# A change to a kernel

A Trainium2 kernel in Tile for eight cores. Each change is traced through the code before it is run; then its result is given, and at the end why.

## The inputs

From the reference program:

~~~python
kernel_name = 'mk_prb_d1_jaxref_r8_db2e30'
~~~

The reference program's inputs, by name, type and shape, before any split over the cores:

~~~text
L0_attn_x: bfloat16 [32, 256, 128]
L0_attn_ln1_g: bfloat16 [128]
L0_attn_ln1_b: bfloat16 [128]
L0_attn_ln2_g: bfloat16 [128]
L0_attn_ln2_b: bfloat16 [128]
L0_attn_rms_in_w: bfloat16 [128]
L0_attn_Wq: bfloat16 [128, 128]
L0_attn_Wk: bfloat16 [128, 128]
L0_attn_Wv: bfloat16 [128, 256]
L0_attn_conv_q_w: bfloat16 [128, 4]
L0_attn_conv_k_w: bfloat16 [128, 4]
L0_attn_conv_v_w: bfloat16 [256, 4]
L0_attn_Wa: bfloat16 [128, 4]
L0_attn_dt_bias: bfloat16 [4]
L0_attn_A_log: bfloat16 [4]
L0_attn_Wb: bfloat16 [128, 4]
L0_attn_Wg: bfloat16 [128, 256]
L0_attn_o_norm_w: bfloat16 [64]
L0_attn_Wo: bfloat16 [256, 128]
L0_attn_W2: bfloat16 [128, 128]
L0_attn_b2: bfloat16 [128]
L0_ffn_shared_up: bfloat16 [2, 64, 128]
L0_ffn_shared_down: bfloat16 [2, 128, 64]
L0_ffn_routed_up: bfloat16 [16, 64, 128]
L0_ffn_routed_down: bfloat16 [16, 128, 64]
L0_ffn_router_w: bfloat16 [16, 128]
~~~

## The kernel

This version passes the check below.

~~~python
import numpy as np
import ml_dtypes
import concourse.bass as bass
import concourse.tile as tile
from concourse import mybir
from concourse.kernels.custom_comms.mesh import tile_mesh_allgather_device
BF = mybir.dt.bfloat16
F32 = mybir.dt.float32
I32 = mybir.dt.int32
ALU = mybir.AluOpType
ACT = mybir.ActivationFunctionType
AX = mybir.AxisListType
PSUM = bass.MemoryType.PSUM
DRAM = bass.MemoryType.DRAM
LEVELS = (1, 2, 4, 8, 16, 32)
def input_shard_spec():
    return {"L0_attn_x": (("core_a", "core_b", "hbm"), None, None)}
def _consts():
    p = np.arange(128)
    q = np.arange(128)
    parts = {}
    parts["ident"] = np.eye(128)
    same = (p[:, None] // 64) == (q[None, :] // 64)
    parts["msj"] = same & (p[:, None] > q[None, :])
    parts["mcum"] = same & (p[:, None] <= q[None, :])
    i64 = np.arange(64)
    parts["mle"] = (p[:, None] % 64) <= i64[None, :]
    parts["neg"] = np.where(same & (q[None, :] >= p[:, None]), 0.0, -30000.0)
    parts["i64"] = (p[:, None] % 64) == i64[None, :]
    parts["i32"] = (p[:, None] % 32) == np.arange(32)[None, :]
    parts["chunk"] = (p[:, None] // 64) == np.arange(2)[None, :]
    lv = []
    for m in LEVELS:
        blk = np.arange(32) // m
        i = p % 64
        ok = ((i[:, None] // (2 * m)) == blk[None, :]) & ((i[:, None] % (2 * m)) >= m)
        diag = i[:, None] == (blk * 2 * m + np.arange(32) % m)[None, :]
        lv.append(np.where(ok, -1.0, 0.0) + diag)
    parts["lmask"] = np.concatenate(lv, 1)
    offs, cols, o = {}, [], 0
    for k, v in parts.items():
        offs[k] = (o, v.shape[1])
        cols.append(v.astype(np.float64))
        o += v.shape[1]
    return np.concatenate(cols, 1).astype(ml_dtypes.bfloat16), offs
def kernel(tc, ins, outs):
    import contextlib
    nc = tc.nc
    V, S, G, T, SY = nc.vector, nc.scalar, nc.gpsimd, nc.tensor, nc.sync
    carr, coff = _consts()
    cdram = nc.inline_tensor(carr, name="own_consts")
    low = np.tile((15 - np.arange(16)).astype(np.int32)[None, :], (128, 1))
    ldram = nc.inline_tensor(low, name="own_low")
    edram = nc.inline_tensor(np.tile(np.eye(128), (1, 8)).astype(ml_dtypes.bfloat16), name="own_eye")
    I = {k[3:]: v for k, v in ins.items()}
    NT = 8
    HV = (0, 1)
    es = contextlib.ExitStack()
    with es:
        cp = es.enter_context(tc.tile_pool(name="cp", bufs=1))
        dr = es.enter_context(tc.tile_pool(name="dr", bufs=1, space=DRAM))
        pp = [es.enter_context(tc.tile_pool(name="pp%d" % f, bufs=2, space=PSUM)) for f in HV]
        px = [es.enter_context(tc.tile_pool(name="px%d" % f, bufs=1, space=PSUM)) for f in HV]
        pf = es.enter_context(tc.tile_pool(name="pf", bufs=2, space=PSUM))
        def sb(shape, dt=BF, name=None, tag=None):
            return cp.tile(shape, dt, name=name, tag=tag or name)
        def two(shape, dt=BF, name=None):
            return [sb(shape, dt, name=name + str(f)) for f in HV]
        def dps(f, dt=F32, n=512):
            return pp[f].tile([128, n], dt, name="dps%d" % f, tag="dps%d" % f)
        def xps(f):
            return px[f].tile([128, 512], F32, name="xps%d" % f, tag="xps%d" % f)
        def fps(dt=F32, n=512):
            return pf.tile([128, n], dt, name="fps", tag="fps")
        def rsqrt(v, y, tmp, out=None):
            V.tensor_scalar(y.bitcast(I32), v.bitcast(I32), 1, None, ALU.logical_shift_right)
            V.tensor_scalar(y.bitcast(I32), y.bitcast(I32), -1.0, float(0x5F3759DF), ALU.mult, ALU.add)
            for it in range(2):
                V.tensor_tensor(tmp, y, y, ALU.mult)
                V.scalar_tensor_tensor(tmp, tmp, -0.5, v, ALU.mult, ALU.mult)
                V.scalar_tensor_tensor(y if out is None or it == 0 else out, tmp, 1.5, y, ALU.add, ALU.mult)
        x = two([128, 4, 128], name="x")
        xin = I["attn_x"][:, :, :].flatten_outer_dims().rearrange("(n p) d -> p n d", p=128)
        for f in HV:
            SY.dma_start(out=x[f][:], in_=xin[:, 4 * f:4 * f + 4, :])
        cst = sb([128, carr.shape[1]], name="cst")
        S.dma_start(out=cst[:], in_=cdram[:, :])
        C = {k: cst[:, o:o + n] for k, (o, n) in coff.items()}
        ident = C["ident"]
        def row_bcast(src, n, name, eng, dt=BF):
            t = sb([128, n], dt, name=name)
            eng.dma_start(out=t[:], in_=src[:].unsqueeze(0).to_broadcast([128, n]))
            return t
        g4 = sb([128, 4, 128], name="g4")
        SY.dma_start(out=g4[:], in_=I["attn_ln1_g"][:].unsqueeze(0).unsqueeze(0).to_broadcast([128, 4, 128]))
        b4 = sb([128, 4, 128], name="b4")
        S.dma_start(out=b4[:], in_=I["attn_ln1_b"][:].unsqueeze(0).unsqueeze(0).to_broadcast([128, 4, 128]))
        wqkv = sb([128, 512], name="wqkv")
        cw = sb([128, 512, 4], name="cw")
        rmsw = sb([128, 1], name="rmsw")
        SY.dma_start(out=rmsw[:], in_=I["attn_rms_in_w"][:].unsqueeze(1))
        for nm, a, b in (("q", 0, 128), ("k", 128, 256), ("v", 256, 512)):
            SY.dma_start(out=wqkv[:, a:b], in_=I["attn_W" + nm][:, :])
            src = I["attn_conv_%s_w" % nm][:, :].rearrange("c k -> (c k)")
            S.dma_start(out=cw[:, a:b, :].rearrange("p c k -> p (c k)"),
                        in_=src.unsqueeze(0).to_broadcast([128, (b - a) * 4]))
        wgab = sb([128, 264], name="wgab")
        SY.dma_start(out=wgab[:, 256:260], in_=I["attn_Wa"][:, :])
        SY.dma_start(out=wgab[:, 260:264], in_=I["attn_Wb"][:, :])
        dtb = row_bcast(I["attn_dt_bias"], 4, "dtb", SY)
        alog = row_bcast(I["attn_A_log"], 4, "alog", SY)
        SY.dma_start(out=wgab[:, 0:256], in_=I["attn_Wg"][:, :])
        rw = sb([16, 128], name="rw")
        SY.dma_start(out=rw[:], in_=I["ffn_router_w"][:, :])
        lowc = sb([128, 16], I32, name="lowc")
        SY.dma_start(out=lowc[:], in_=ldram[:, :])
        upn = sb([128, 9, 128], name="upn")
        SY.dma_start(out=upn[:, 0, :], in_=I["ffn_shared_up"][:, :, :].rearrange("s e h -> (s e) h"))
        SY.dma_start(out=upn[:, 1:9, :], in_=I["ffn_routed_up"][:, :, :].rearrange("(a b) e h -> (b e) a h", b=2))
        dnn = sb([128, 18, 64], name="dnn")
        SY.dma_start(out=dnn[:, 0:2, :], in_=I["ffn_shared_down"][:, :, :].rearrange("s h e -> h s e"))
        SY.dma_start(out=dnn[:, 2:18, :], in_=I["ffn_routed_down"][:, :, :].rearrange("s h e -> h s e"))
        wo = sb([128, 2, 128], name="wo")
        SY.dma_start(out=wo[:], in_=I["attn_Wo"][:, :].rearrange("(a p) d -> p a d", p=128))
        w2 = sb([128, 128], name="w2")
        SY.dma_start(out=w2[:], in_=I["attn_W2"][:, :])
        onw = sb([128, 1], name="onw")
        SY.dma_start(out=onw[0:64, :], in_=I["attn_o_norm_w"][:].unsqueeze(1))
        SY.dma_start(out=onw[64:128, :], in_=I["attn_o_norm_w"][:].unsqueeze(1))
        g2 = sb([128, 1], name="g2")
        SY.dma_start(out=g2[:], in_=I["attn_ln2_g"][:].unsqueeze(1))
        lb2 = sb([128, 1], name="lb2")
        SY.dma_start(out=lb2[:], in_=I["attn_ln2_b"][:].unsqueeze(1))
        b2 = sb([1, 128], name="b2")
        SY.dma_start(out=b2[:], in_=I["attn_b2"][:].unsqueeze(0))
        zero = sb([128, 512], name="zero")
        V.memset(zero[:].bitcast(F32), 0.0)
        warm = fps()
        for _ in range(36):
            T.matmul(warm[:], zero[:, 0:128], zero[:], start=True, stop=True)
        hT = two([128, 2, 259], name="hT")
        for f in HV:
            G.memset(hT[f][:, :, 0:3], 0.0)
        ones = sb([1, 128], name="ones")
        G.memset(ones[:], 1.0)
        dtb8 = sb([128, 8], F32, name="dtb8")
        G.memset(dtb8[:], 0.0)
        TT = [two([128, 2, 4, 128], name="TT%d_" % h) for h in range(4)]
        XB = [[two([128, 4, 128], name="X%d_%d_" % (k, h)) for h in range(4)] for k in range(2)]
        eye4 = edram[:, 0:512].rearrange("p (a i) -> p a i", a=4)
        for k in range(3):
            for f in HV:
                for h in range(4):
                    SY.dma_start(out=TT[h][f][:, 0] if k == 0 else XB[k - 1][h][f][:], in_=eye4)
        rms32 = sb([128, 1], F32, name="rms32")
        G.tensor_copy(rms32[:], rmsw[:])
        wtap = sb([128, 4, 512], name="wtap")
        for i in range(4):
            G.tensor_tensor(wtap[:, i, :], wqkv[:], cw[:, :, i], ALU.mult)
        G.tensor_copy(dtb8[:, 0:4], dtb[:])
        G.tensor_scalar(wgab[:, 260:264], wgab[:, 260:264], -1.0, None, ALU.mult)
        al = sb([128, 4], F32, name="al")
        xn = two([128, 4, 128], name="xn")
        xnT = two([128, 4, 128], name="xnT")
        qkv = two([128, 4, 512], name="qkv")
        gs = two([128, 2, 512], name="gs")
        g_all = sb([128, 8, 4], name="g_bf")
        g_bf = [g_all[:, 0:4, :], g_all[:, 4:8, :]]
        sb_all = sb([128, 8, 4], F32, name="sbeta")
        sbeta = [sb_all[:, 0:4, :], sb_all[:, 4:8, :]]
        eG = two([128, 40], F32, name="eG")
        last = [None, None, None, None]
        def htile(n, off=3):
            c = (n % 2) * 128 + off
            return hT[n // 4][:, (n % 4) // 2, c:c + 128]
        def norms(f):
            st = sb([128, 4, 6], F32, name="st%d" % f)
            mv = sb([128, 4, 2], F32, name="mv%d" % f)
            for n in range(4):
                V.bn_stats(out=st[:, n, :], in_=x[f][:, n, :])
            for n in range(4):
                V.bn_aggr(out=mv[:, n, :], in_=st[:, n, :])
            va = sb([128, 2, 4], F32, name="va%d" % f)
            s12 = sb([128, 2, 4], F32, name="s12%d" % f)
            ta = sb([128, 2, 4], F32, name="ta%d" % f)
            V.tensor_scalar(va[:, 0, :], mv[:, :, 1], 1e-5, None, ALU.add)
            V.tensor_scalar(va[:, 1, :], mv[:, :, 1], 1.0 + 1e-5, 1e-10, ALU.mult, ALU.add)
            rsqrt(va[:], s12[:], ta[:])
            h0 = sb([128, 4, 128], name="u%d" % f)
            h1 = sb([128, 4, 128], name="h1%d" % f)
            hsq = sb([128, 128], name="hsq%d" % f)
            rr = sb([128, 4], F32, name="rr%d" % f)
            for n in range(4):
                V.tensor_scalar(h0[:, n, :], x[f][:, n, :], mv[:, n, 0:1], s12[:, 1, n:n + 1], ALU.subtract, ALU.mult)
            V.tensor_tensor(h0[:], h0[:], g4[:], ALU.mult)
            V.tensor_tensor(h1[:], h0[:], b4[:], ALU.add)
            for n in range(4):
                S.activation(hsq[:], h1[:, n, :], ACT.Square, accum_out=rr[:, n:n + 1])
            V.tensor_scalar(rr[:], rr[:], 1.0 / 128, 1e-6, ALU.mult, ALU.add)
            r = sb([128, 4], F32, name="r%d" % f)
            tb_ = sb([128, 4], F32, name="tb%d" % f)
            rsqrt(rr[:], r[:], tb_[:])
            ps = dps(f, BF, 512)
            for n in range(4):
                h1_last = V.tensor_scalar(h1[:, n, :], h1[:, n, :], r[:, n:n + 1], None, ALU.mult)
                T.transpose(ps[:, n * 128:(n + 1) * 128], h1[:, n, :], ident)
            S.activation(hT[f][:, :, 3:259], ps[:].rearrange("p (b t) -> p b t", b=2), ACT.Copy, scale=rms32[:])
            if f == 1:
                S.activation(al[:], alog[:], ACT.Exp)
            nm = sb([128, 4], F32, name="nm%d" % f)
            V.scalar_tensor_tensor(nm[:], mv[:, :, 0], -1.0, s12[:, 0, :], ALU.mult, ALU.mult)
            return nm, s12, h1_last
        def xnorm(f, nm, s12):
            for n in range(4):
                S.activation(xn[f][:, n, :], x[f][:, n, :], ACT.Identity, bias=nm[:, n:n + 1], scale=s12[:, 0, n:n + 1])
            ps = fps(BF, 512)
            for n in range(4):
                T.transpose(ps[:, n * 128:(n + 1) * 128], xn[f][:, n, :], ident)
            S.activation(xnT[f][:].rearrange("p n t -> p (n t)"), ps[:], ACT.Copy)
        D = [two([128, 512], name="D%d_" % h) for h in range(4)]
        ab = xps(0)
        zs = {k: sb([128, 8, 8], F32, name="z_" + k) for k in ("z", "a", "w", "y", "e", "d")}
        def gates():
            z, za, w1, y0, ey, dn = (zs[k] for k in ("z", "a", "w", "y", "e", "d"))
            for n in range(8):
                T.matmul(ab[:, n * 8:(n + 1) * 8], htile(n), wgab[:, 256:264], start=True, stop=True)
            V.tensor_tensor(z[:], ab[:, 0:64].rearrange("p (n k) -> p n k", n=8), dtb8[:].unsqueeze(1).to_broadcast([128, 8, 8]), ALU.add)
            V.scalar_tensor_tensor(za[:], z[:], -1.0, z[:], ALU.mult, ALU.max)
            S.activation(za[:], za[:], ACT.Exp, scale=-1.0)
            V.tensor_scalar(w1[:], za[:], 2.0, None, ALU.add)
            V.reciprocal(w1[:], w1[:])
            V.scalar_tensor_tensor(y0[:], za[:], 2.0, w1[:], ALU.mult, ALU.mult)
            e = S.activation(ey[:], y0[:], ACT.Exp)
            V.scalar_tensor_tensor(dn[:], za[:], 1.0, ey[:], ALU.add, ALU.add)
            V.scalar_tensor_tensor(ey[:], za[:], 1.0, ey[:], ALU.add, ALU.subtract)
            V.reciprocal(dn[:], dn[:])
            V.scalar_tensor_tensor(ey[:], ey[:], 2.0, dn[:], ALU.mult, ALU.mult)
            V.scalar_tensor_tensor(ey[:], za[:], 0.02, ey[:], ALU.is_ge, ALU.mult)
            V.tensor_tensor(y0[:], y0[:], ey[:], ALU.add)
            V.scalar_tensor_tensor(z[:], z[:], 0.0, y0[:], ALU.max, ALU.add)
            V.scalar_tensor_tensor(g_all[:], z[:, :, 0:4], -1.0, al[:].unsqueeze(1).to_broadcast([128, 8, 4]), ALU.mult, ALU.mult)
            return e
        def decay(f):
            gflat = g_bf[f].rearrange("p n h -> p (n h)")
            cg = dps(f)
            T.matmul(cg[:, 0:16], C["mcum"], gflat, start=True, stop=True)
            T.matmul(cg[:, 16:32], C["msj"], gflat, start=True, stop=True)
            S.activation(eG[f][:, 0:32], cg[:, 0:32], ACT.Exp)
            rhsD = [sb([128, 4, 64], name="rhsD%d_%d" % (h, f)) for h in range(4)]
            for h in range(4):
                (G if h % 2 else V).tensor_tensor(
                    rhsD[h][:], C["mle"].unsqueeze(1).to_broadcast([128, 4, 64]),
                    g_bf[f][:, :, h:h + 1].to_broadcast([128, 4, 64]), ALU.mult)
            for h in range(4):
                ps = dps(f)
                T.matmul(ps[:], C["msj"], rhsD[h][:].unsqueeze(2).to_broadcast([128, 4, 2, 64]), start=True, stop=False)
                T.matmul(ps[:], ident, C["neg"].unsqueeze(1).to_broadcast([128, 4, 128]), start=False, stop=True)
                S.activation(D[h][f][:], ps[:], ACT.Exp)
        ediag = two([128, 8, 32], F32, name="ediag")
        def chunk_decay(f):
            gflat = g_bf[f].rearrange("p n h -> p (n h)")
            gexp = sb([128, 16, 32], name="gexp%d" % f)
            G.tensor_copy(gexp[:], gflat.unsqueeze(2).to_broadcast([128, 16, 32]))
            cg = dps(f)
            for n in range(4):
                T.matmul(cg[:, 2 * n:2 + 2 * n], gexp[:, 4 * n:4 * n + 4, :].rearrange("p h k -> p (h k)"), C["chunk"], start=True, stop=True)
            last[f] = S.activation(eG[f][:, 32:40], cg[:, 0:8], ACT.Exp)
            G.tensor_tensor(ediag[f][:], eG[f][:, 32:40].unsqueeze(2).to_broadcast([128, 8, 32]),
                            C["i32"].unsqueeze(1).to_broadcast([128, 8, 32]), ALU.mult)
        def silu2(dst, ps):
            last[3] = S.activation(dst, ps[:], ACT.Silu)
        def project(f):
            for n in range(4):
                ps = dps(f)
                for i in range(4):
                    T.matmul(ps[:], htile(4 * f + n, i), wtap[:, i, :], start=(i == 0), stop=(i == 3))
                silu2(qkv[f][:, n, :], ps)
        def gate_proj(f):
            for a in range(2):
                ps = fps()
                T.matmul(ps[:], wgab[:, a * 128:(a + 1) * 128], hT[f][:, :, 3:259], start=True, stop=True)
                silu2(gs[f][:, a, :], ps)
        kn = two([128, 4, 128], name="kn")
        qn = two([128, 4, 128], name="qn")
        qg = two([128, 4, 128], name="qg")
        kT = two([128, 4, 128], name="kT")
        qT_ = two([128, 4, 128], name="qT_")
        R = two([128, 4, 4, 96], name="R")
        PK = two([128, 4, 4, 192], name="PK")
        Lb = [two([128, 4, 128], name="Lb%d_" % h) for h in range(4)]
        def l2(f):
            qsq = sb([128, 4, 256], name="qsq%d" % f, tag="sq%d" % f)
            V.tensor_tensor(qsq[:], qkv[f][:, :, 0:256], qkv[f][:, :, 0:256], ALU.mult)
            ss = sb([128, 4, 8], F32, name="ss%d" % f)
            V.tensor_reduce(ss[:], qsq[:].rearrange("p n (h d) -> p n h d", d=32), axis=AX.X, op=ALU.add)
            V.tensor_scalar(ss[:], ss[:], 1e-6, None, ALU.add)
            rs = sb([128, 4, 8], F32, name="rs%d" % f)
            tr = sb([128, 4, 8], F32, name="tr%d" % f)
            rsqrt(ss[:], rs[:], tr[:])
            cq = sb([128, 4, 4], F32, name="cq%d" % f)
            V.tensor_scalar(cq[:], rs[:, :, 0:4], 32.0 ** -0.5, None, ALU.mult)
            return cq, rs
        def hv(t, a):
            return t[:, :, a:a + 128].rearrange("p n (h d) -> p n h d", d=32)
        def hb(c, d=32):
            return c.unsqueeze(3).to_broadcast([128, 4, 4, d])
        def scale(f, cq, rs):
            eGi = eG[f][:, 0:16].rearrange("p (n h) -> p n h", n=4)
            eGd = eG[f][:, 16:32].rearrange("p (n h) -> p n h", n=4)
            ck = sb([128, 4, 4], F32, name="ck%d" % f)
            V.tensor_tensor(ck[:], rs[:, :, 4:8], sbeta[f], ALU.mult)
            kn_last = V.tensor_tensor(hv(kn[f], 0), hv(qkv[f], 128), hb(ck[:]), ALU.mult)
            ps = dps(f, BF, 512)
            for n in range(4):
                T.transpose(ps[:, n * 128:(n + 1) * 128], kn[f][:, n, :], ident)
            S.activation(kT[f][:].rearrange("p n t -> p (n t)"), ps[:], ACT.Copy)
            ckd = sb([128, 4, 4], F32, name="ckd%d" % f)
            V.tensor_tensor(ckd[:], ck[:], eGd, ALU.mult)
            ckd2 = sb([128, 2, 4, 4], F32, name="ckd2%d" % f)
            V.tensor_tensor(ckd2[:].rearrange("p c n h -> p c (n h)"),
                            ckd[:].rearrange("p n h -> p (n h)").unsqueeze(1).to_broadcast([128, 2, 16]),
                            C["chunk"].unsqueeze(2).to_broadcast([128, 2, 16]), ALU.mult)
            ckg = sb([128, 4, 4], F32, name="ckg%d" % f)
            V.scalar_tensor_tensor(ckg[:], ck[:], -1.0, eGi, ALU.mult, ALU.mult)
            cqg = sb([128, 4, 4], F32, name="cqg%d" % f)
            V.tensor_tensor(cqg[:], cq[:], eGi, ALU.mult)
            G.tensor_tensor(hv(qn[f], 0), hv(qkv[f], 0), hb(cq[:]), ALU.mult)
            G.tensor_tensor(R[f][:, :, :, 0:32].rearrange("p h n d -> p n h d"), hv(qkv[f], 128), hb(ckg[:]), ALU.mult)
            G.tensor_tensor(R[f][:, :, :, 32:96].rearrange("p h n d -> p n h d"),
                            qkv[f][:, :, 256:512].rearrange("p n (h d) -> p n h d", d=64), hb(sbeta[f], 64), ALU.mult)
            G.tensor_tensor(hv(qg[f], 0), hv(qkv[f], 0), hb(cqg[:]), ALU.mult)
            for c in range(2):
                G.tensor_tensor(PK[f][:, :, :, 128 + 32 * c:160 + 32 * c].rearrange("p h n d -> p n h d"),
                                hv(qkv[f], 128), hb(ckd2[:, c]), ALU.mult)
            return kn_last
        def q_transpose(f):
            ps = dps(f, BF, 512)
            for n in range(4):
                T.transpose(ps[:, n * 128:(n + 1) * 128], qn[f][:, n, :], ident)
            S.activation(qT_[f][:].rearrange("p n t -> p (n t)"), ps[:], ACT.Copy)
        def kq(f, h, which):
            r = slice(32 * h, 32 * h + 32)
            ps = dps(f)
            for n in range(4):
                T.matmul(ps[:, n * 128:(n + 1) * 128], kT[f][r, n, :], (qT_ if which else kT)[f][r, n, :],
                         start=(n == 0), stop=True, skip_group_check=True, tile_position=(32 * h, 0))
            dst = PK[f][:, h, :, 0:128] if which else Lb[h][f][:]
            V.tensor_tensor(dst, ps[:].rearrange("p (n i) -> p n i", n=4),
                            D[h][f][:].rearrange("p (n i) -> p n i", n=4), ALU.mult)
            if not which:
                G.affine_select(out=dst, in_=dst, pattern=[[0, 4], [-1, 128]], compare_op=ALU.not_equal, fill=1.0, base=0, channel_multiplier=1)
        gB = sb([128, 8, 1024], name="gB")
        def router():
            ps = fps()
            rps = fps(BF, 1024)
            T.transpose(rps[:, 0:16], rw[:], ident[0:16, 0:16])
            rwT = sb([128, 16], name="rwT")
            V.tensor_copy(rwT[:], rps[:, 0:16])
            for n in range(NT):
                T.matmul(ps[:, n * 16:(n + 1) * 16], xnT[n // 4][:, n % 4, :], rwT[:], start=True, stop=True)
            lg = ps[:, 0:128].rearrange("p (n r) -> p n r", n=NT)
            mx = sb([128, NT], F32, name="mx")
            V.tensor_reduce(mx[:], lg, axis=AX.X, op=ALU.max)
            ee = sb([128, NT, 16], F32, name="ee")
            V.tensor_tensor(ee[:], lg, mx[:].unsqueeze(2).to_broadcast([128, NT, 16]), ALU.subtract)
            last[2] = S.activation(ee[:], ee[:], ACT.Exp)
            es_ = sb([128, NT], F32, name="es")
            V.tensor_reduce(es_[:], ee[:], axis=AX.X, op=ALU.add)
            V.reciprocal(es_[:], es_[:])
            eu = sb([128, NT, 16], F32, name="eu")
            V.tensor_scalar(eu[:].bitcast(I32), ee[:].bitcast(I32), -16, None, ALU.bitwise_and)
            V.tensor_tensor(eu[:].bitcast(I32), eu[:].bitcast(I32), lowc[:].unsqueeze(1).to_broadcast([128, NT, 16]), ALU.bitwise_or)
            m8 = sb([128, NT, 8], F32, name="m8")
            for n in range(NT):
                V.max(m8[:, n, :], eu[:, n, :])
            V.tensor_tensor(eu[:], eu[:], m8[:, :, 3:4].to_broadcast([128, NT, 16]), ALU.is_ge)
            V.tensor_tensor(ee[:], ee[:], eu[:], ALU.mult)
            gt = sb([128, NT, 16], name="gt")
            V.tensor_tensor(gt[:], ee[:], es_[:].unsqueeze(2).to_broadcast([128, NT, 16]), ALU.mult)
            gps = fps(BF, 1024)
            for n in range(NT):
                T.transpose(gps[0:16, n * 128:(n + 1) * 128], gt[:, n, :], ident)
            gT = sb([16, 1024], name="gT")
            V.tensor_copy(gT[:], gps[0:16, :])
            gdr = dr.tile([16, 1024], BF, name="gdr")
            SY.dma_start(out=gdr[:], in_=gT[:])
            gview = gdr[:].rearrange("(a b) t -> b a t", b=2)
            for e in range(2):
                SY.dma_start(out=gB[e * 64:(e + 1) * 64, :, :],
                             in_=gview[e].unsqueeze(0).to_broadcast([64, 8, 1024]))
        def cols(t, m, second):
            v = t.rearrange("p n (b s j) -> p (n b) s j", s=2, j=m)
            return v[:, :, 1 if second else 0, :]
        def level(lv, f, h, xp):
            m = LEVELS[lv]
            nb = 32 // m
            lm = C["lmask"][:, lv * 32:(lv + 1) * 32].rearrange("p (b j) -> p b j", j=m)
            end = m == 32
            tt = TT[h][f]
            X = tt[:, 0] if lv == 0 else XB[lv % 2][h][f][:]
            ps = xp[:, (h % 2) * 256:(h % 2) * 256 + 256]
            for n in range(4):
                src = ident.unsqueeze(1) if lv == 0 else tt[:, 0, n:n + 1, :]
                T.matmul(ps[:, n * 64:(n + 1) * 64], Lb[h][f][:, n, :], cols(src, m, False),
                         start=True, stop=True, skip_group_check=True)
            yield
            xf = cols(X, m, False)
            V.tensor_tensor(xf.rearrange("p (g b) j -> p g b j", b=nb),
                            ps.rearrange("p (g b j) -> p g b j", b=nb, j=m),
                            lm.unsqueeze(1).to_broadcast([128, 8, nb, m]), ALU.mult)
            if lv == 0:
                ps = dps(f, BF, 512)
                for n in range(4):
                    T.transpose(ps[:, n * 128:(n + 1) * 128], X[:, n, :], ident)
                S.activation(tt[:, 1].rearrange("p n i -> p (n i)"), ps[:], ACT.Copy)
                return
            ps = dps(f)
            for n in range(4):
                if not end:
                    T.matmul(ps[:, n * 64:(n + 1) * 64], tt[:, 1, n, :], cols(X[:, n:n + 1, :], m, False),
                             start=True, stop=True, skip_group_check=True)
                T.matmul(ps[:, 256 + n * 64:256 + (n + 1) * 64], X[:, n, :], cols(tt[:, 1, n:n + 1, :], m, True),
                         start=True, stop=True, skip_group_check=True)
            if end:
                S.activation(cols(tt[:, 1], m, True), ps[:, 256:512].rearrange("p (n j) -> p n j", j=m), ACT.Copy)
            else:
                base = tt[:].rearrange("p a n i -> p (a n i)")
                sel = bass.AP(base.tensor, base.offset, [list(base.ap[0]), [512 + m, 2], [2 * m, 8 * nb], [1, m]])
                S.activation(sel, ps[:].rearrange("p (a n j) -> p a n j", a=2, j=m), ACT.Copy)
            if 1 <= lv < 4:
                G.tensor_copy(xf.rearrange("p (g b) j -> p g b j", b=2 * nb),
                              cols(ident.unsqueeze(1), m, False).unsqueeze(1).to_broadcast([128, 4, 2 * nb, m]))
        def levels():
            for lv in range(6):
                for u in range(2):
                    for f in HV:
                        xp = xps(f)
                        run(level(lv, f, 2 * u, xp), level(lv, f, 2 * u + 1, xp))
                for f in HV:
                    if lv == 1:
                        q_transpose(f)
                    if lv in (2, 3):
                        for h in (2 * lv - 4, 2 * lv - 3):
                            kq(f, h, 1)
        Z = [sb([128, 4, 512], name="Z%d" % f, tag="qkv%d" % f)[:].rearrange("p a b -> p (a b)")[:, 0:1536].rearrange("p (h n d) -> p h n d", h=4, n=4) for f in HV]
        qT = two([128, 4, 128], name="qT")
        AT = two([128, 4, 2, 32], name="AT")
        Sb = two([128, 2, 3, 64], name="Sb")
        og = two([128, 2, 4, 128], name="og")
        osq = [sb([128, 2, 4, 128], name="osq%d" % f, tag="sq%d" % f) for f in HV]
        x1 = two([128, 4, 128], F32, name="x1")
        every_ = {}
        def back(f, n0, K):
            nt, tl = slice(n0, n0 + K), "%d_%d" % (f, n0)
            ns = range(n0, n0 + K)
            nb = K // 2
            hs = 4 // K
            for h0 in range(0, 4, hs):
                ps = dps(f)
                for h in range(h0, h0 + hs):
                    for n in ns:
                        o = ((h - h0) * K + n - n0) * 96
                        T.matmul(ps[:, o:o + 96], TT[h][f][:, 1, n, :], R[f][:, h, n, :],
                                 start=(o == 0), stop=True, skip_group_check=True)
                S.activation(Z[f][:, h0:h0 + hs, nt, :].rearrange("p h n d -> p h (n d)"),
                             ps[:, 0:384].rearrange("p (h d) -> p h d", h=hs), ACT.Copy)
            yield
            pB = xps(f)
            first = True
            for c, cn in ((0, ns), (1, ns[::2])):
                for k, n in enumerate(cn):
                    o = c * 64 * K + k * 64
                    for h in range(4):
                        T.matmul(pB[32 * h:32 * h + 32, o:o + 64], PK[f][:, h, n, 128 + 32 * c:160 + 32 * c], Z[f][:, h, n, 32:96],
                                 start=first, stop=True, skip_group_check=True, tile_position=(0, 32 * h))
                    first = False
            for m0 in range(n0, n0 + K, 2):
                ps = dps(f)
                for k in range(2):
                    n = m0 + k
                    T.matmul(ps[:, k * 192:k * 192 + 128], qg[f][:, n, :], ident, start=(k == 0), stop=False, skip_group_check=True)
                    for h in range(4):
                        T.matmul(ps[32 * h:32 * h + 32, k * 192:(k + 1) * 192], Z[f][:, h, n, 0:32], PK[f][:, h, n, :],
                                 start=False, stop=True, skip_group_check=True, tile_position=(0, 32 * h))
                pv = ps[:, 0:384].rearrange("p (n d) -> p n d", d=192)
                V.tensor_tensor(AT[f][:, m0:m0 + 2].rearrange("p n c d -> p n (c d)"), pv[:, :, 128:192],
                                ediag[f][:, 2 * m0:2 * m0 + 4, :].rearrange("p (n c) d -> p n (c d)", c=2), ALU.add)
                S.activation(qT[f][:, m0:m0 + 2, :], pv[:, :, 0:128], ACT.Copy)
            yield
            b0 = n0 // 2
            bs = slice(b0, b0 + nb)
            B0 = pB[:, 0:64 * K].rearrange("p (b s v) -> p b s v", s=2, v=64)
            B1 = pB[:, 64 * K:64 * K + 64 * nb].rearrange("p (b v) -> p b v", v=64)
            V.tensor_copy(Sb[f][:, bs, 0, :], B0[:, :, 0, :])
            for j, dst in ((1, B1), (2, B0[:, :, 1, :])):
                for b in range(nb):
                    for h in range(4):
                        r = slice(32 * h, 32 * h + 32)
                        n = n0 + 2 * b
                        a = AT[f][r, n, 1, :] if j == 1 else AT[f][r, n + 1, 0, :]
                        T.matmul(dst[r, b, :], a, Sb[f][r, b0 + b, j - 1, :], start=False, stop=True,
                                 skip_group_check=True, tile_position=(32 * h, 32 * h))
                V.tensor_copy(Sb[f][:, bs, j, :], dst)
                yield
            for hh in range(2):
                ps = dps(f)
                for k in range(2):
                    h = 2 * hh + k
                    for n in ns:
                        o = (n - n0) * 128
                        T.matmul(ps[64 * k:64 * k + 64, o:o + 128], Z[f][:, h, n, 32:96], PK[f][:, h, n, 0:128],
                                 start=(n == n0), stop=False, skip_group_check=True, tile_position=(0, 64 * k))
                for j in (1, 2, 3):
                    for b in range(nb):
                        for k in range(2):
                            h = 2 * hh + k
                            r = slice(32 * h, 32 * h + 32)
                            n, c = n0 + 2 * b + j // 2, j % 2
                            o = (n - n0) * 128 + c * 64
                            T.matmul(ps[64 * k:64 * k + 64, o:o + 64], Sb[f][r, b0 + b, j - 1, :],
                                     qT[f][r, n, c * 64:c * 64 + 64], start=False, stop=True, skip_group_check=True,
                                     tile_position=(32 * h, 64 * k))
                S.activation(osq[f][:, hh, nt, :].rearrange("p n t -> p (n t)"), ps[:, 0:128 * K], ACT.Square)
                V.tensor_tensor(og[f][:, hh, nt, :].rearrange("p n t -> p (n t)"), ps[:, 0:128 * K], gs[f][:, hh, 128 * n0:128 * (n0 + K)], ALU.mult)
            yield
            ps = dps(f)
            for n in ns:
                for hh in range(2):
                    o = (n - n0) * 4 + hh * 2
                    T.matmul(ps[:, o:o + 2], osq[f][:, hh, n, :], C["chunk"], start=True, stop=True)
            so = sb([128, 4 * K], F32, name="so" + tl)
            V.tensor_scalar(so[:], ps[:, 0:4 * K], 1.0 / 64, 1e-6, ALU.mult, ALU.add)
            ro = sb([128, 4 * K], F32, name="ro" + tl)
            rt = sb([128, 4 * K], F32, name="rt" + tl)
            rob = sb([128, 4 * K], name="rob" + tl)
            rsqrt(so[:], ro[:], rt[:], rob[:])
            yield
            for hh in range(2):
                ps = dps(f)
                for n in ns:
                    for k in range(2):
                        o = (n - n0) * 4 + hh * 2 + k
                        T.matmul(ps[64 * k:64 * k + 64, (n - n0) * 128:(n - n0 + 1) * 128],
                                 rob[:, o:o + 1].to_broadcast([128, 64]), ident, start=True, stop=True)
                ogv = og[f][:, hh, nt, :].rearrange("p n t -> p (n t)")
                V.tensor_tensor(ogv, ogv, ps[:, 0:128 * K], ALU.mult)
            yield
            xv = x1[f]
            W = 128 * K
            ps = dps(f)
            for n in ns:
                for hh in range(2):
                    o = (n - n0) * 128
                    T.matmul(ps[:, o:o + 128], og[f][:, hh, n, :], wo[:, hh, :], start=(hh == 0), stop=(hh == 1))
            V.tensor_tensor(xv[:, nt, :], ps[:, 0:W].rearrange("p (n d) -> p n d", n=K), xn[f][:, nt, :], ALU.add)
            st2 = sb([128, K, 6], F32, name="st2" + tl)
            mv2 = sb([128, K, 2], F32, name="mv2" + tl)
            for n in range(K):
                V.bn_stats(out=st2[:, n, :], in_=xv[:, n0 + n, :])
            for n in range(K):
                V.bn_aggr(out=mv2[:, n, :], in_=st2[:, n, :])
            yield
            v2 = sb([128, K], F32, name="v2" + tl)
            V.tensor_scalar(v2[:], mv2[:, :, 1], 1e-5, None, ALU.add)
            r2 = sb([128, K], F32, name="r2" + tl)
            t2 = sb([128, K], F32, name="t2" + tl)
            rsqrt(v2[:], r2[:], t2[:])
            yield
            h2 = sb([128, K, 128], name="h2" + tl)
            ps = dps(f, BF, 512)
            for n in range(K):
                V.tensor_scalar(h2[:, n, :], xv[:, n0 + n, :], mv2[:, n, 0:1], r2[:, n:n + 1], ALU.subtract, ALU.mult)
                T.transpose(ps[:, n * 128:(n + 1) * 128], h2[:, n, :], ident)
            h2T = sb([128, W], name="h2T" + tl)
            S.activation(h2T[:], ps[:, 0:W], ACT.Identity, bias=lb232[:], scale=g232[:])
            xvf = xv[:, nt, :].rearrange("p n d -> p (n d)")
            G.tensor_tensor(xvf, xvf, xs[f][:, 128 * n0:128 * n0 + W], ALU.add)
            ge = sb([128, W], name="ge" + tl)
            ps = dps(f)
            T.matmul(ps[:, 0:W], ones[:], b2[:].unsqueeze(1).to_broadcast([1, K, 128]), start=True, stop=False, skip_group_check=True)
            for n in range(K):
                T.matmul(ps[:, n * 128:(n + 1) * 128], h2T[:, n * 128:(n + 1) * 128], w2[:], start=False, stop=True, skip_group_check=True)
            with tc.issue_after(last[1].ins), tc.issue_after(last[2].ins):
                S.activation(ge[:], ps[:, 0:W], ACT.Gelu)
            mine = sb([128, W], name="mine" + tl)
            V.tensor_tensor(mine[:], ge[:], xvf, ALU.add)
            if f not in every_:
                every_[f] = sb([128, 9, 512], name="every%d" % f, tag="big%d" % f)
            every = every_[f][:].rearrange("p a b -> p (a b)")[:, 1024 * n0:1024 * n0 + 8 * W].rearrange("p (r w) -> p r w", r=8)
            tile_mesh_allgather_device(tc, every, mine[:], "R p f -> S p R f", replica_groups=[list(range(8))])
            for r in range(8):
                (SY if r % 2 == 0 else S).dma_start(out=ov[r][:, 4 * f + n0:4 * f + n0 + K, :], in_=every[:, r, :].rearrange("p (n d) -> p n d", n=K))
        ov = outs[0][:, :, :].flatten_outer_dims().rearrange("(r n p) d -> r p n d", r=8, p=128)
        upT = sb([128, 9, 128], name="upT")
        dnT = sb([128, 9, 128], name="dnT")
        onw32 = sb([128, 1], F32, name="onw32")
        g232 = sb([128, 1], F32, name="g232")
        lb232 = sb([128, 1], F32, name="lb232")
        act = [sb([128, 9, 512], name="act%d" % f, tag="big%d" % f) for f in HV]
        xs = two([128, 512], name="xs")
        def ffn_weights():
            dv = dnn[:].rearrange("p (a b) e -> p a (b e)", b=2)
            for src, dst in ((upn[:], upT), (dv, dnT)):
                for a0, a1 in ((0, 5), (5, 9)):
                    ps = fps(BF, 1024)
                    for a in range(a0, a1):
                        T.transpose(ps[:, (a - a0) * 128:(a - a0 + 1) * 128], src[:, a, :], ident)
                    S.activation(dst[:, a0:a1, :].rearrange("p a d -> p (a d)"), ps[:, 0:(a1 - a0) * 128], ACT.Copy)
            G.tensor_copy(onw32[:], onw[:])
            G.tensor_scalar(wo[:].rearrange("p a d -> p (a d)"), wo[:].rearrange("p a d -> p (a d)"), onw32[:], None, ALU.mult)
            G.tensor_copy(g232[:], g2[:])
            G.tensor_copy(lb232[:], lb2[:])
        def ffn(f):
            with tc.issue_after(last[1].ins), tc.issue_after(last[2].ins):
                for a in range(9):
                    ps = fps()
                    T.matmul(ps[:], upT[:, a, :], xnT[f][:].rearrange("p n t -> p (n t)"), start=True, stop=True)
                    S.activation(act[f][:, a, :], ps[:], ACT.Gelu)
                    if a > 0:
                        G.tensor_tensor(act[f][:, a, :], act[f][:, a, :], gB[:, a - 1, f * 512:(f + 1) * 512], ALU.mult)
            ps = fps()
            for n in range(4):
                for a in range(9):
                    T.matmul(ps[:, n * 128:(n + 1) * 128], act[f][:, a, n * 128:(n + 1) * 128], dnT[:, a, :], start=(a == 0), stop=(a == 8))
            V.tensor_tensor(xs[f][:], ps[:], x[f][:].rearrange("p n d -> p (n d)"), ALU.add)
        def run(*gens):
            gens = list(gens)
            while gens:
                for g in list(gens):
                    try:
                        next(g)
                    except StopIteration:
                        gens.remove(g)
        nm0, s0, _ = norms(0)
        nm1, s1, _ = norms(1)
        ey_exp = gates()
        with tc.issue_after(ey_exp.ins):
            for f in HV:
                project(f)
            for f in HV:
                gate_proj(f)
        with tc.issue_after(last[3].ins):
            S.activation(sb_all[:], zs["z"][:, :, 4:8], ACT.Exp, scale=-0.5)
            nr = []
            for f in HV:
                nr.append(l2(f))
            for f in HV:
                decay(f)
                scale(f, *nr[f])
                for h in range(4):
                    kq(f, h, 0)
            for f in HV:
                chunk_decay(f)
        xnorm(0, nm0, s0)
        xnorm(1, nm1, s1)
        with tc.issue_after(last[3].ins):
            router()
        levels()
        ffn_weights()
        ffn(0)
        ffn(1)
        run(back(0, 0, 2), back(0, 2, 2), back(1, 0, 2), back(1, 2, 2))
~~~

## The check

Each version is built for the chip and then run in the instruction-level simulator with its race detector on. The run must end, and the outputs must be finite and agree with the reference within bounds. A version can fail by a data race, a semaphore race, a deadlock, NaN or inf, wrong values, a read of memory that it has not written, or a refusal by the build. The simulator fills memory that was never written with NaN and refuses most reads of bytes that still belong to an earlier tile. Tile gives a tile its slot at its first write; tiles of one tag take their slots in the order in which the code first writes them, while other ready work may be reordered; a deadlock over slots is found when the kernel is built.

## Change 1, to the kernel above

~~~diff
--- before.py
+++ after.py
@@ -169,7 +169,7 @@
         sb_all = sb([128, 8, 4], F32, name="sbeta")
         sbeta = [sb_all[:, 0:4, :], sb_all[:, 4:8, :]]
         eG = two([128, 40], F32, name="eG")
-        last = [None, None, None, None]
+        last = [None] * 6
         def htile(n, off=3):
             c = (n % 2) * 128 + off
             return hT[n // 4][:, (n % 4) // 2, c:c + 128]
@@ -324,6 +324,8 @@
             V.scalar_tensor_tensor(ckg[:], ck[:], -1.0, eGi, ALU.mult, ALU.mult)
             cqg = sb([128, 4, 4], F32, name="cqg%d" % f)
             V.tensor_tensor(cqg[:], cq[:], eGi, ALU.mult)
+            return cqg, ckd2, ckg
+        def pool_copies(f, cq, cqg, ckd2, ckg):
             G.tensor_tensor(hv(qn[f], 0), hv(qkv[f], 0), hb(cq[:]), ALU.mult)
             G.tensor_tensor(R[f][:, :, :, 0:32].rearrange("p h n d -> p n h d"), hv(qkv[f], 128), hb(ckg[:]), ALU.mult)
             G.tensor_tensor(R[f][:, :, :, 32:96].rearrange("p h n d -> p n h d"),
@@ -332,7 +334,6 @@
             for c in range(2):
                 G.tensor_tensor(PK[f][:, :, :, 128 + 32 * c:160 + 32 * c].rearrange("p h n d -> p n h d"),
                                 hv(qkv[f], 128), hb(ckd2[:, c]), ALU.mult)
-            return kn_last
         def q_transpose(f):
             ps = dps(f, BF, 512)
             for n in range(4):
@@ -348,7 +349,7 @@
             V.tensor_tensor(dst, ps[:].rearrange("p (n i) -> p n i", n=4),
                             D[h][f][:].rearrange("p (n i) -> p n i", n=4), ALU.mult)
             if not which:
-                G.affine_select(out=dst, in_=dst, pattern=[[0, 4], [-1, 128]], compare_op=ALU.not_equal, fill=1.0, base=0, channel_multiplier=1)
+                last[4 + f] = G.affine_select(out=dst, in_=dst, pattern=[[0, 4], [-1, 128]], compare_op=ALU.not_equal, fill=1.0, base=0, channel_multiplier=1)
         gB = sb([128, 8, 1024], name="gB")
         def router():
             ps = fps()
@@ -430,18 +431,16 @@
             if 1 <= lv < 4:
                 G.tensor_copy(xf.rearrange("p (g b) j -> p g b j", b=2 * nb),
                               cols(ident.unsqueeze(1), m, False).unsqueeze(1).to_broadcast([128, 4, 2 * nb, m]))
-        def levels():
+        def levels(f):
             for lv in range(6):
                 for u in range(2):
-                    for f in HV:
-                        xp = xps(f)
-                        run(level(lv, f, 2 * u, xp), level(lv, f, 2 * u + 1, xp))
-                for f in HV:
-                    if lv == 1:
-                        q_transpose(f)
-                    if lv in (2, 3):
-                        for h in (2 * lv - 4, 2 * lv - 3):
-                            kq(f, h, 1)
+                    xp = xps(f)
+                    run(level(lv, f, 2 * u, xp), level(lv, f, 2 * u + 1, xp))
+                if lv == 1:
+                    q_transpose(f)
+                if lv in (2, 3):
+                    for h in (2 * lv - 4, 2 * lv - 3):
+                        kq(f, h, 1)
         Z = [sb([128, 4, 512], name="Z%d" % f, tag="qkv%d" % f)[:].rearrange("p a b -> p (a b)")[:, 0:1536].rearrange("p (h n d) -> p h n d", h=4, n=4) for f in HV]
         qT = two([128, 4, 128], name="qT")
         AT = two([128, 4, 2, 32], name="AT")
@@ -566,10 +565,12 @@
             t2 = sb([128, K], F32, name="t2" + tl)
             rsqrt(v2[:], r2[:], t2[:])
             yield
+            nm2 = sb([128, K], F32, name="nm2" + tl)
+            V.scalar_tensor_tensor(nm2[:], mv2[:, :, 0], -1.0, r2[:], ALU.mult, ALU.mult)
             h2 = sb([128, K, 128], name="h2" + tl)
             ps = dps(f, BF, 512)
             for n in range(K):
-                V.tensor_scalar(h2[:, n, :], xv[:, n0 + n, :], mv2[:, n, 0:1], r2[:, n:n + 1], ALU.subtract, ALU.mult)
+                S.activation(h2[:, n, :], xv[:, n0 + n, :], ACT.Identity, bias=nm2[:, n:n + 1], scale=r2[:, n:n + 1])
                 T.transpose(ps[:, n * 128:(n + 1) * 128], h2[:, n, :], ident)
             h2T = sb([128, W], name="h2T" + tl)
             S.activation(h2T[:], ps[:, 0:W], ACT.Identity, bias=lb232[:], scale=g232[:])
@@ -641,22 +642,29 @@
                 gate_proj(f)
         with tc.issue_after(last[3].ins):
             S.activation(sb_all[:], zs["z"][:, :, 4:8], ACT.Exp, scale=-0.5)
-            nr = []
+            nr, sc = [], []
             for f in HV:
                 nr.append(l2(f))
             for f in HV:
                 decay(f)
-                scale(f, *nr[f])
+                sc.append(scale(f, *nr[f]))
                 for h in range(4):
                     kq(f, h, 0)
+        with tc.issue_after(last[3].ins):
             for f in HV:
-                chunk_decay(f)
+                with tc.issue_after(last[4 + f].ins):
+                    pool_copies(f, nr[f][0], *sc[f])
+            with tc.issue_after(last[5].ins):
+                for f in HV:
+                    chunk_decay(f)
+        levels(0)
         xnorm(0, nm0, s0)
         xnorm(1, nm1, s1)
         with tc.issue_after(last[3].ins):
             router()
-        levels()
         ffn_weights()
         ffn(0)
+        run(back(0, 0, 2), back(0, 2, 2))
+        levels(1)
         ffn(1)
-        run(back(0, 0, 2), back(0, 2, 2), back(1, 0, 2), back(1, 2, 2))
+        run(back(1, 0, 2), back(1, 2, 2))
~~~

### Trace

1. The hunks, in order.
 - `last = [None] * 6`: two more Python slots.
 - `scale` now returns `cqg, ckd2, ckg`. Its Pool multiplies move to `pool_copies`, which writes qn, R, qg and PK columns 128:192. `return kn_last` goes.
 - `kq` stores its `affine_select` in `last[4 + f]`.
 - `levels` takes f and loses its two f loops. It writes tags xps, dps, TT, XB, PK and qT_.
 - `back` gains tile nm2 and forms h2 on ScalarE.
 - The driver splits the `issue_after` block, puts `pool_copies` after the selects and `chunk_decay` after `last[5]`, runs `levels(0)` before xnorm, and runs `back(0,...)` before `levels(1)` and `ffn(1)`.

2. Indices and arguments. `chunk_decay` writes last[0] and last[1], router last[2], silu2 last[3], and kq last[4] and last[5]. Six entries hold them all. `sc.append(scale(...))` stores (cqg, ckd2, ckg), and `pool_copies(f, nr[f][0], *sc[f])` fills (f, cq, cqg, ckd2, ckg) in that order. `nr[f][0]` is cq from l2. `kn_last` was not used by the old driver. Names and order agree.

3. Can the new Pool edges close a cycle? `pool_copies(0)` follows the select of `kq(0,3,0)`. That select needs `Lb`, which comes from a PSUM product of kT with itself and from `D[3][0]`. kT comes from kn, which scale still writes on VectorE. D comes from decay, whose Pool part is `rhsD` for h = 1 and 3. None reads qn, R, qg or PK. For f=1 the same holds with last[5]. The later kq calls have `which` = 1 and skip the `if not which` line, so the handles stay as read. The edges point to earlier Pool work only.

4. `chunk_decay` sits under last[3] and last[5]. Its Pool lines `gexp` and `ediag` get the Pool edge and its Exp gets the ScalarE edge. Does its PSUM tile block something that last[5] needs? `cg = dps(0)` is first written after every dps(0) tile of decay, scale and kq, all of which drain to SBUF without chunk_decay. `levels(0)` takes dps(0) after cg(0), and cg(0) waits only for gexp. There is no loop.

5. Producers for `levels(0)`. Level 0 reads Lb[h][0] after the select, and writes TT[h][0][:,0] over the eye that the DMA put there. At lv=1 `q_transpose(0)` reads qn[0], written by `pool_copies(0)` earlier in code. At lv=2 kq takes h 0 and 1, at lv=3 h 2 and 3, writing PK columns 0:128. At lv=5, `end` updates TT[:,1]. The f loops shared nothing across f: xps0/xps1 and dps0/dps1 are separate tags. Each u makes one xp, and its two generators use columns 0:256 and 256:512, as h%2 says. `levels` itself has no yield, so the plain call executes.

6. Is everything read by `back(0,...)` written before it? TT[h][0] and PK columns 0:128 come from levels(0). R, qg and PK columns 128:192 come from pool_copies. ediag[0] comes from chunk_decay, gs[0] from gate_proj, and xn[0] from xnorm, which is now after levels(0) but before back. The scaled wo, g232 and lb232 come from ffn_weights, xs[0] from ffn(0), and last[1] and last[2] from chunk_decay and router. Every one precedes it. For `back(1,...)`, levels(1) and ffn(1) come first.

7. Shared SBUF tags. Z[0] uses tag qkv0 and is first written in back(0); qkv0 is last read by scale and pool_copies, both earlier, with their reads tracked. `every_[0]` uses tag big0 after act[0], whose last reader is the dnT matmul in ffn(0). For f=1, act[1] is written in ffn(1) and `every_[1]` in back(1). osq follows qsq under sq0. Per tag, the order is that of first writes in code.

8. Could back(0) hang on xps0, with one slot? Trip 1 of `run` fills Z for n0=0, then for n0=2. Trip 2 writes pB of the first generator, then pB of the second, which needs the slot. The first pB is freed by its `j == 2` copy in trip 4. That needs AT and Sb of the first generator and no dps tile in trips 3 and 4. The second generator's ps tiles in trip 2 do not read its pB. So the first chain finishes, the slot passes on, and the second pB proceeds. In trip 5, dps tiles follow in code order; each drains inside its own segment. For f=1 the chain is identical on xps1. The f=1 chain never held an f=0 slot, so splitting the run removes only interleaving.

9. The tag fps, two slots. Order is warm, gate_proj, xnorm, router, ffn_weights, ffn(0), ffn(1). Router writes rps first, then ps, then gps: rps is copied to rwT before ps is written, so gps can take its slot. back and levels use no fps.

10. Collectives. The four `tile_mesh_allgather_device` calls were traced as (0,0), (0,2), (1,0), (1,2) and still are. Now levels(1) and ffn(1) stand between the second and third. Can a core stall on a peer that waits for it? The `ov` stores on SY and S wait for gathered data; each peer's `mine` for (0,·) depends on its own f=0 work and on earlier f=1 items such as last[1], never on levels(1). All cores run one program. The internals of the collective are not printed. No DMA follows between except the out stores, to disjoint slices 4f+n0 of `ov`.

11. The h2 change. `nm2` is -mean·r2, F32 [128,2], written by VectorE before use; names "nm20_0" to "nm21_2" differ from "nm0" and "nm1". ScalarE computes func(scale·in + bias) with per-partition operands, as the Trainium skill's ScalarE page states, so the result is r2·x − mean·r2, which equals (x − mean)·r2. Input x1 is F32 SBUF, output bf16 SBUF, both legal. The Pool line that adds xs into `xvf` in place comes later and must wait for these ScalarE reads; Tile tracks this write-after-read. Growth is four 8-byte tiles.

12. PSUM banks: pp 4, px 2, pf 2, still 8. Bank pairs between engines are within tracked tiles. Matmul start flags are untouched.

13. Weighing. No producer is lost, no slot order is inverted, and the added edges point backwards. The riskiest new access is the read of qn, R and PK by `q_transpose(0)` and back(0), now fed by `pool_copies`, closed by `pool_copies(f, nr[f][0], *sc[f])` standing before `levels(0)`. Next is the collective in mid-kernel, closed by its independence from levels(1). The forecast is a pass.

Verdict before the run: it passes the check (chance of passing: 86 in 100).

### Result

The version passed the check.

## Why change 1 passed

A near version produced NaN or inf:

~~~text
concourse.bass_interp.WorkerFailure: Worker process crashed during simulation: 1 (exit code 1), 2 (exit code 1), 3 (exit code 1), 4 (exit code 1), 5 (exit code 1), 6 (exit code 1), 7 (exit code 1), 8 (exit code 1)
Worker 1 raised bass_rust.NonfiniteError: dps0_858 has 65536 nan elements, 100%
(The other workers' errors are in this exception's `raised`, and on stderr.)
~~~

From that version to this one:

~~~diff
--- before.py
+++ after.py
@@ -651,5 +651,4 @@
                 for h in range(4):
                     kq(f, h, 0)
-        levels(0)
         with tc.issue_after(last[3].ins):
             for f in HV:
@@ -659,4 +658,5 @@
                 for f in HV:
                     chunk_decay(f)
+        levels(0)
         xnorm(0, nm0, s0)
         xnorm(1, nm1, s1)
~~~

Rule, from the code and the message: a tile must be written, in code order, before its first reader; here the transpose's read of bytes never written gave NaN.

The change takes the qn multiply out of `scale` and puts it in `pool_copies`. `levels(0)` then reads that tile at `lv == 1`: `q_transpose(0)` transposes `qn[f][:, n, :]` for four n into `dps(f, BF, 512)`. Nothing else writes qn. Here `pool_copies(f, nr[f][0], *sc[f])` stands in the block before `levels(0)`, so the read depends on it. `issue_after(last[4 + f].ins)` holds the Pool work only behind selects already traced.

The near version had `levels(0)` before that block. Its first consumer of a `pool_copies` result was `q_transpose(0)`, so all of `qn[0]` was still unwritten. The message fits: `dps0_858 has 65536 nan elements, 100%`, and 128 x 512 = 65536. The message names only the PSUM tile, and `q_transpose(0)` is the first writer that fits. The `dps` tiles of `level` at `lv` 0 to 4 and of `kq(0, h, 1)` have the same count, but `level` reads only written tiles, such as `Lb`, `TT` and `XB`, and `kq(0, h, 1)` comes after the bad transpose. Either way the NaN comes from the unwritten `qn[0]`, since the two versions differ only in where `levels(0)` stands and it reads nothing else from the moved-past block.

R and the upper columns of PK are read only in `back`, later in both versions. Behaviour on a chip was not run.

The trace in hindsight. The forecast was right. Step 5 decided it: "reads qn[0], written by `pool_copies(0)` earlier in code" is the very order the near version breaks, and step 13 names it as the riskiest access. The pass settles the doubts of steps 4 and 8 on slot cycles and of step 10 on the collectives with `levels(1)` and `ffn(1)` between them, the former at the build and the latter for the simulator only. Step 10 rested on left-out lines, as it says: the collective's internals are not printed.

To carry over. When writes are split out of one function into a later one, as with `pool_copies`, find the first reader of each moved tile, helpers called inside loops included, and check that the new call stands before it.
